# Rescheduling of one-off work in phase A: bias and ternary-weight preparation at the start, global-maximum reduction at the end (Vector and Tensor queues)

A Trainium2 kernel in raw Bass, reviewed for correctness before it was run.

## The reference

~~~python
import numpy as np
import jax
import jax.numpy as jnp
def _softmax(x, axis=-1):
    return jax.nn.softmax(x, axis=axis)
def _gelu(x):
    return jax.nn.gelu(x, approximate=True)
def _silu(x):
    return jax.nn.silu(x)
def _sigmoid(x):
    return jax.nn.sigmoid(x)
def _layernorm(x, axis=-1, eps=1e-05):
    m = jnp.mean(x, axis=axis, keepdims=True)
    v = jnp.var(x, axis=axis, keepdims=True)
    return (x - m) / jnp.sqrt(v + eps)
def _scatter_add(tgt, idx, src, axis=0):
    return tgt.at[idx].add(src)
def _segment_sum(src, seg, n):
    return jax.ops.segment_sum(src, seg, n)
kernel_name = 'mk_prb_d1_jaxref_r4_d62a74'
def setup_inputs(seed: int=0):
    np.random.seed(seed)
    _w = jnp.asarray
    def _L0_attn_setup():
        import jax, jax.numpy as jnp
        import numpy as np
        B, N, D = (4, 1024, 256)
        H, F = (16, 64)
        HD = D // H
        EPS_ATTN = 1e-08
        EPS_LN = 1e-05
        def _layernorm(x, gamma, beta):
            mu = jnp.mean(x, axis=-1, keepdims=True)
            var = jnp.var(x, axis=-1, keepdims=True)
            return (x - mu) * jax.lax.rsqrt(var + EPS_LN) * gamma + beta
        key = jax.random.key(seed)
        ks = jax.random.split(key, 10)
        def kaiming(k, shape):
            fan_in = shape[1]
            return jax.random.normal(k, shape, jnp.float32) * jnp.sqrt(2.0 / fan_in)
        pm = jax.random.normal(ks[0], (H, HD, F), jnp.float32)
        return {'x': jax.random.normal(ks[1], (B, N, D), jnp.float32), 'proj': pm, 'w_qkv': kaiming(ks[2], (3 * D, D)), 'w_out': kaiming(ks[3], (D, D)), 'b_out': jnp.zeros((D,), jnp.float32), 'gamma': jnp.ones((D,), jnp.float32), 'beta': jnp.zeros((D,), jnp.float32), 'w1': kaiming(ks[4], (4 * D, D)), 'b1': jnp.zeros((4 * D,), jnp.float32), 'w2': kaiming(ks[5], (D, 4 * D)), 'b2': jnp.zeros((D,), jnp.float32)}
    _L0_attn_in = _L0_attn_setup()
    def _L0_ffn_setup():
        import jax, jax.numpy as jnp
        import numpy as np
        LN_EPS = 0.001
        EPS = 1e-05
        QB = 128.0
        def ste_round(x):
            return x + jax.lax.stop_gradient(jnp.round(x) - x)
        key = jax.random.key(seed)
        k1, k2 = jax.random.split(key)
        x = jax.random.normal(k1, (4, 2048, 256), dtype=jnp.float32)
        weight = jax.random.normal(k2, (256, 256), dtype=jnp.float32) * 0.02
        ln_gamma = jnp.ones((256,), dtype=jnp.float32)
        ln_beta = jnp.zeros((256,), dtype=jnp.float32)
        return {'x': x, 'weight': weight, 'ln_gamma': ln_gamma, 'ln_beta': ln_beta}
    _L0_ffn_in = _L0_ffn_setup()
    _d = {'L0_attn_x': _L0_attn_in['x'], 'L0_attn_proj': _L0_attn_in['proj'], 'L0_attn_w_qkv': _L0_attn_in['w_qkv'], 'L0_attn_w_out': _L0_attn_in['w_out'], 'L0_attn_b_out': _L0_attn_in['b_out'], 'L0_attn_gamma': _L0_attn_in['gamma'], 'L0_attn_beta': _L0_attn_in['beta'], 'L0_attn_w1': _L0_attn_in['w1'], 'L0_attn_b1': _L0_attn_in['b1'], 'L0_attn_w2': _L0_attn_in['w2'], 'L0_attn_b2': _L0_attn_in['b2'], 'L0_ffn_weight': _L0_ffn_in['weight'], 'L0_ffn_ln_gamma': _L0_ffn_in['ln_gamma'], 'L0_ffn_ln_beta': _L0_ffn_in['ln_beta']}
    _x0 = _d['L0_attn_x']
    _d['L0_attn_x'] = jax.random.normal(jax.random.fold_in(jax.random.key(seed), 1), (8, 2048, 256), dtype=_x0.dtype)
    del _x0
    return _d
def reference(L0_attn_x, L0_attn_proj, L0_attn_w_qkv, L0_attn_w_out, L0_attn_b_out, L0_attn_gamma, L0_attn_beta, L0_attn_w1, L0_attn_b1, L0_attn_w2, L0_attn_b2, L0_ffn_weight, L0_ffn_ln_gamma, L0_ffn_ln_beta):
    def _L0_attn_ref(x, proj, w_qkv, w_out, b_out, gamma, beta, w1, b1, w2, b2):
        import jax, jax.numpy as jnp
        import numpy as np
        B, N, D = (4, 1024, 256)
        H, F = (16, 64)
        HD = D // H
        EPS_ATTN = 1e-08
        EPS_LN = 1e-05
        def _layernorm(x, gamma, beta):
            mu = jnp.mean(x, axis=-1, keepdims=True)
            var = jnp.var(x, axis=-1, keepdims=True)
            return (x - mu) * jax.lax.rsqrt(var + EPS_LN) * gamma + beta
        residual = x
        b, n, d = x.shape
        qkv = x @ w_qkv.T
        q, k, v = jnp.split(qkv, 3, axis=-1)
        def to_heads(t):
            return t.reshape(b, n, H, HD).transpose(0, 2, 1, 3)
        q, k, v = (to_heads(q), to_heads(k), to_heads(v))
        q_f = jax.nn.elu(jnp.einsum('bhnd,hdf->bhnf', q, proj)) + 1.0
        k_f = jax.nn.elu(jnp.einsum('bhnd,hdf->bhnf', k, proj)) + 1.0
        kv = jnp.einsum('bhnf,bhnd->bhfd', k_f, v)
        attn = jnp.einsum('bhnf,bhfd->bhnd', q_f, kv)
        k_sum = jnp.sum(k_f, axis=2)
        z = 1.0 / (jnp.einsum('bhnf,bhf->bhn', q_f, k_sum) + EPS_ATTN)
        attn = attn * z[..., None]
        attn = attn.transpose(0, 2, 1, 3).reshape(b, n, d)
        x = residual + attn @ w_out.T + b_out
        x = _layernorm(x, gamma, beta)
        h = jax.nn.gelu(x @ w1.T + b1, approximate=False)
        x = x + h @ w2.T + b2
        x = _layernorm(x, gamma, beta)
        return x
    def _L0_ffn_ref(x, weight, ln_gamma, ln_beta):
        import jax, jax.numpy as jnp
        import numpy as np
        LN_EPS = 0.001
        EPS = 1e-05
        QB = 128.0
        def ste_round(x):
            return x + jax.lax.stop_gradient(jnp.round(x) - x)
        mu = jnp.mean(x, axis=-1, keepdims=True)
        var = jnp.var(x, axis=-1, keepdims=True)
        xn = (x - mu) * jax.lax.rsqrt(var + LN_EPS) * ln_gamma + ln_beta
        beta = jnp.mean(jnp.abs(weight))
        w_q = jnp.clip(ste_round(weight / (beta + EPS)), -1.0, 1.0)
        gamma = jnp.max(jnp.abs(xn))
        xq = jnp.clip(xn * QB / gamma, -QB + EPS, QB - EPS)
        y = jnp.einsum('bsd,du->bsu', xq, w_q)
        return y * (gamma * beta / QB)
    x = L0_attn_x
    xn = _layernorm(x, axis=-1)
    x = x + _L0_attn_ref(xn, L0_attn_proj, L0_attn_w_qkv, L0_attn_w_out, L0_attn_b_out, L0_attn_gamma, L0_attn_beta, L0_attn_w1, L0_attn_b1, L0_attn_w2, L0_attn_b2) + _L0_ffn_ref(xn, L0_ffn_weight, L0_ffn_ln_gamma, L0_ffn_ln_beta)
    return x
_drawn_inputs = setup_inputs
def setup_inputs(seed=0):
    import zlib
    import numpy as np
    out = dict(_drawn_inputs(seed))
    spreads = {'L0_attn_b_out': (0.0, 0.1),
     'L0_attn_gamma': (1.0, 0.2),
     'L0_attn_beta': (0.0, 0.1),
     'L0_attn_b1': (0.0, 0.1),
     'L0_attn_b2': (0.0, 0.1),
     'L0_ffn_ln_gamma': (1.0, 0.6),
     'L0_ffn_ln_beta': (0.0, 0.73)}
    factors = {'L0_attn_proj': 8.607}
    for name, (base, spread) in spreads.items():
        noise = np.random.default_rng([zlib.crc32(name.encode()), seed]).standard_normal(out[name].shape)
        drawn = base * np.exp(spread * noise) if base else spread * noise
        out[name] = jnp.asarray(drawn.astype(out[name].dtype))
    for name, factor in factors.items():
        out[name] = (out[name] * factor).astype(out[name].dtype)
    return out
~~~

## The kernel before

This version passed the check below.

Parts that the change does not touch are left out, as marked.

~~~python
from contextlib import ExitStack
import concourse.bass as bass
from concourse import mybir
F32 = mybir.dt.float32
F32R = mybir.dt.float32r
F16 = mybir.dt.float16
ALU = mybir.AluOpType
ACT = mybir.ActivationFunctionType
AX_X = mybir.AxisListType.X
P = 128
B, N, D = 8, 2048, 256
H, HD, F = 16, 16, 64
FF = 4 * D
TILES = 4
GT = TILES * P
GPB = N // GT
GROUPS = B * GPB
KD = D // P
HC = H * F // P
FC = FF // P
VW = HD + 1
CW = 2 * VW
KVW = HC * CW
PAIR = 2 * 512
EPS_LN = 1e-5
EPS_ATTN = 1e-8
EPS_FFN_LN = 1e-3
EPS_FFN = 1e-5
QB = 128.0
CLIP = QB - EPS_FFN
PASSES = (0, 0), (0, 1), (1, 0)
PAIR_D = 2 * HD
STACK = len(PASSES) * PAIR_D
W_SCALE = 2.0 ** 6
KV_SCALE = 1.0 / N
# ... lines 36 to 39 left out
def dma_nth(b, u):
    return b * (16 * GPB // 2) + 16 * ((u - u % 2) // 2 + 1)
def over_groups(eng, step, lead, last=GPB):
    for u in range(-lead, GPB):
        step(0, u)
# ... lines 45 to 49 left out
def linear_attention_block(nc, x, proj, w_qkv, w_out, b_out, gamma, beta, w1, b1, w2, b2,
# ... lines 51 to 53 left out
    with ExitStack() as ctx:
        def sb(name, shape, dt=F32):
            return ctx.enter_context(nc.sbuf_tensor(name, shape, dt))
        def sem(name):
            return ctx.enter_context(nc.semaphore(name))
        ps = ctx.enter_context(nc.psum_tensor("ps", [P, 8, 512], F32))
# ... lines 60 to 83 left out
        q_parts = nc.dram_tensor("q_parts", [GROUPS, 2, KD * P, GT], F16).ap()
# ... lines 85 to 127 left out
        QUERY_PAIRS = (2, 0, 3, 2)
# ... lines 129 to 198 left out
        WEIGHT_SLOTS = (0, 1, 2, 3, 0, 1)
# ... lines 200 to 224 left out
        def _(sp):
# ... lines 226 to 256 left out
            for dst, src in ((gamma_row, gamma), (beta_row, beta), (bout_row, b_out), (b2_row, b2)):
                sp.dma_start(dst[:], src.partition_broadcast(P)).then_inc(ld_rows, 16)
            over_groups(sp, load_a, 3)
            load_a(B - 1, GPB)
            sp.wait_ge(xnT_mm, GROUPS)
# ... lines 262 to 268 left out
            def move_b(b, u):
# ... lines 270 to 294 left out
                if exists(b, u + 1):
                    transpose_parts(b, u + 1, n1_parts, nT, n1_hi, n1_lo, nT_moved)
            over_groups(sp, move_b, 3)
            move_b(B - 1, GPB)
            for s in stored:
                sp.wait_ge(s, 16 * GROUPS // 2)
        @block.gpsimd
        def _(pool):
# ... lines 303 to 318 left out
            def norm_a(b, u):
# ... lines 320 to 349 left out
                low(u, 1)
            over_groups(pool, norm_a, 4)
            norm_a(B - 1, GPB)
            pool.wait_ge(z_used, GROUPS)
            pool.wait_ge(xnT_mm, GROUPS)
            def step_b(b, u):
# ... lines 356 to 395 left out
                if exists(b, u + 3):
# ... lines 397 to 403 left out
                    last.then_inc(xnb_ready, 1)
            over_groups(pool, step_b, 3)
            step_b(B - 1, GPB)
        @block.scalar
        def _(act):
# ... lines 409 to 425 left out
            act.copy(proj_stack[0:STACK], raw_stack[0:STACK]).then_inc(stack_hi, 1)
            def step_a(b, u):
                def high(w, t):
                    if exists(b, w):
# ... lines 430 to 480 left out
                queries_high(1)
            over_groups(act, step_a, 4)
            step_a(B - 1, GPB)
            def step_b(b, u):
                def hidden_units(p):
# ... lines 486 to 530 left out
                    hidden_units(2)
                if exists(b, u + 1):
                    k = (u + 1) % 2
                    act.wait_ge(xnb_ready, nth(b, u + 1))
                    if exists(b, u):
                        act.wait_ge(zs_lo, nth(b, u))
                    for t in range(TILES):
                        last = act.activation(z[:, t, :], xin[:, k, t, :], ACT.Copy, scale=stat[:, k, 4 + t:5 + t])
                    last.then_inc(zb_ready, 1)
                if exists(b, u):
                    hidden_units(3)
                if exists(b, u + 2):
                    query_exp(0)
                    query_exp(1)
                    query_exp(2)
                    query_high(0)
                if exists(b, u + 1):
                    act.wait_ge(n1_ready, nth(b, u + 1))
                    if exists(b, u):
                        act.wait_ge(w1_mm, nth(b, u, 4, 4))
                    act.copy(parts_by_tiles(n1_parts[0]), by_chunks(n1)).then_inc(n1_hi, 1)
                if exists(b, u + 2):
                    query_exp(3)
                    query_high(1)
                    query_high(2)
                    query_high(3)
                if exists(b, u + 1):
                    act.wait_ge(zT_mm, nth(b, u + 1))
                    act.wait_ge(scales_ready, 1)
                    if exists(b, u):
                        act.wait_ge(zs_lo, nth(b, u))
                    for c in range(KD):
                        last = act.activation(zq[:, c, :], ps[:, 6 + c, :], ACT.Identity, bias=bz[:, c:c + 1], scale=gz[:, c:c + 1])
                    last.then_inc(zq_affine, 1)
            over_groups(act, step_b, 3)
            step_b(B - 1, GPB)
        @block.vector
        def _(dve):
            def hold():
                dve.sem_inc(dve_held, 1)
            dve.memset(x2[:], 0.0).then_inc(proj_zero, 1)
            dve.memset(kv_mask[:], 0.0).then_inc(mask_zero, 1)
            dve.wait_ge(mask_zero, 1)
            mask_c = kv_mask[:].rearrange("p (c w) -> p c w", w=CW)
            dve.memset(mask_c[0:F, :, 0:VW], KV_SCALE).then_inc(mask_ready, 1)
            dve.memset(mask_c[F:P, :, VW:CW], KV_SCALE).then_inc(mask_ready, 1)
            def low_parts(n, done):
                dve.wait_ge(wT_hi, done)
                for (lo, src), (hi, _) in zip(weight_parts(n, 1), weight_parts(n, 0)):
                    if hi.dtype == F16:
                        last = dve.scalar_tensor_tensor(lo, src, W_SCALE, hi, ALU.mult, ALU.subtract)
                    else:
                        last = dve.tensor_tensor(lo, src, hi.bitcast(F32), ALU.subtract)
                last.then_inc(wT_lo, 1)
            def other_weights():
                dve.wait_ge(wT_hi, 5)
                for c in range(KD):
                    last = dve.scalar_tensor_tensor(w1s[1][:, c, :], w1T[:, c, :], gamma_col[:, c:c + 1],
                                                    w1s[0][:, c, :], ALU.mult, ALU.subtract)
                last.then_inc(wT_lo, 1)
                dve.wait_ge(stack_hi, 1)
                low_rows = slice(STACK - PAIR_D, STACK)
                dve.tensor_tensor(proj_stack[low_rows], raw_stack[low_rows], proj_stack[low_rows], ALU.subtract).then_inc(stack_lo, 1)
                dve.wait_ge(b1_mm, 1)
                dve.wait_ge(ld_cols, 16 * 5)
                dve.scalar_tensor_tensor(b1_col[:], ps[:, 4, 0:FC], 1.0 / W_SCALE, b1_col[:], ALU.mult, ALU.add).then_inc(b1_done, 1)
                dve.wait_ge(ld_rows, 16 * 4)
                dve.tensor_tensor(b2_row[:], b2_row[:], beta_row[:], ALU.add).then_inc(w_chain, 1)
                dve.wait_ge(w_sum, 1)
                dve.tensor_scalar(w_mean, ps[:, 5, 0:1], 1.0 / (D * D), None, ALU.mult).then_inc(w_chain, 1)
                dve.wait_ge(w_chain, 2)
                dve.tensor_scalar(w_half, w_mean, EPS_FFN, 0.5, ALU.add, ALU.mult).then_inc(w_chain, 1)
                dve.tensor_scalar(y_scale, w_mean, 1.0 / QB, None, ALU.mult).then_inc(w_chain, 1)
                dve.wait_ge(w_chain, 3)
                dve.tensor_scalar(w_minus_half, w_half, -1.0, None, ALU.mult).then_inc(w_chain, 1)
                flat_ffn = raw_ffn.rearrange("p k u -> p (k u)")
                dve.tensor_scalar(tern_a, flat_ffn, w_half, None, ALU.is_gt).then_inc(w_chain, 1)
                dve.wait_ge(w_chain, 6)
                dve.tensor_scalar(tern_b, flat_ffn, w_minus_half, None, ALU.is_lt).then_inc(w_chain, 1)
                dve.wait_ge(w_chain, 7)
                dve.tensor_tensor(ternary[:].rearrange("p k u -> p (k u)"), tern_a, tern_b, ALU.subtract).then_inc(tern_done, 1)
            def moments(b, u, src, bn_t, mv_t, bn_s, mv_s):
                for t in range(TILES):
                    last = dve.bn_stats(bn_t[:, t, :], src[:, t, :])
                last.then_inc(bn_s, 1)
                dve.wait_ge(bn_s, nth(b, u))
                hold()
                for t in range(TILES):
                    last = dve.bn_aggr(mv_t[:, t, :], bn_t[:, t, :])
                last.then_inc(mv_s, 1)
                dve.wait_ge(mv_s, nth(b, u))
            def step_a(b, u, meanwhile=None):
                def extremes(best, op, done):
                    if exists(b, u + 2):
                        dve.wait_ge(z_ready, nth(b, u + 2))
                        if exists(b, u + 1):
                            dve.wait_ge(done, nth(b, u + 1))
                        else:
                            dve.wait_ge(zinit, 2)
                        dve.tensor_tensor(best, best, z[:], op).then_inc(done, 1)
                def feature_sum(t):
                    if exists(b, u):
                        dve.wait_ge(kf_exp, nth(b, u, t + 1, 4))
                        dve.scalar_tensor_tensor(key_feat[t], pair_flat(1 + t % 2), 0.0, key_feat[t],
                                                 ALU.max, ALU.add).then_inc(kf_ready, 1)
                def values_low(i):
                    if exists(b, u + 1):
                        k = (u + 1) % 2
                        dve.wait_ge(v_hi, nth(b, u + 1, i + 1, 2))
                        dve.tensor_tensor(head_values(1, k, i), ps[:, 7, :].rearrange("p (h e) -> p h e", e=HD), head_values(0, k, i),
                                          ALU.subtract).then_inc(v_ready, 1)
                def queries_low(i):
                    if exists(b, u + 2):
                        dve.wait_ge(q_hi, nth(b, u + 2, i + 1, 2))
                        dve.tensor_tensor(qT[1][:, i, :], ps[:, (0, 7)[i], :], qT[0][:, i, :], ALU.subtract).then_inc(q_lo, 1)
                ahead = exists(b, u + 4)
                k = u % 2
                if exists(b, u + 2):
# ... lines 649 to 652 left out
                extremes(zmax, ALU.max, zmax_done)
                if meanwhile:
                    meanwhile()
                feature_sum(1)
                if exists(b, u + 2):
# ... lines 658 to 663 left out
                if batch_ends:
                    dve.wait_ge(kv_mm, nth(b, u - 1, 4, 4))
                    dve.wait_ge(mask_ready, 2)
                    dve.tensor_tensor(kv_new, ps[:, 6, 0:KVW], kv_mask[:], ALU.mult).then_inc(kv_new_done, 1)
                if ahead:
                    dve.wait_ge(x_loaded[k], dma_nth(b, u + 4))
                    for t in range(TILES):
                        last = dve.bn_stats(bn[:, t, :], xin[:, k, t, :])
                    last.then_inc(bn_done, 1)
                feature_sum(2)
                if ahead:
                    dve.wait_ge(bn_done, nth(b, u + 4))
                    hold()
                    for t in range(TILES):
                        last = dve.bn_aggr(mv[:, t, :], bn[:, t, :])
                    last.then_inc(mv_done, 1)
                if batch_ends:
                    saved = kv_cols(b + u // GPB - 1)
                    dve.wait_ge(kv_new_done, b + u // GPB)
                    dve.tensor_copy(saved[:, 0:KVW], kv_new).then_inc(kv_hi, 1)
                queries_low(0)
                if ahead:
                    dve.wait_ge(mv_done, nth(b, u + 4))
                    if exists(b, u + 2):
                        dve.wait_ge(stat_saved, nth(b, u + 2))
                    dve.tensor_scalar(stat[:, k, 8:12], mv[:, :, 0], -1.0, None, ALU.mult)
                    if exists(b, u + 3):
                        dve.wait_ge(std_ready, nth(b, u + 3))
                    dve.tensor_scalar(pw[:, 0:TILES], mv[:, :, 1], EPS_LN, None, ALU.add).then_inc(ve_done, 1)
                if ahead:
                    dve.wait_ge(ve_done, nth(b, u + 4))
                    dve.reciprocal(inv[:], pw[:, 0:TILES]).then_inc(inv_done, 1)
                if batch_ends:
                    dve.wait_ge(kv_hi, b + u // GPB)
                    dve.tensor_tensor(saved[:, KVW:2 * KVW], kv_new, saved[:, 0:KVW], ALU.subtract).then_inc(kv_saved, 1)
                feature_sum(3)
                if ahead:
                    dve.wait_ge(inv_done, nth(b, u + 4))
                    dve.tensor_tensor(inv[:], inv[:], mv[:, :, 1], ALU.mult).then_inc(ratio_done, 1)
                queries_low(1)
                if ahead:
                    dve.wait_ge(ratio_done, nth(b, u + 4))
                    dve.tensor_scalar(pw[:, TILES:8], inv[:], EPS_FFN_LN, None, ALU.add).then_inc(pw_ready, 1)
                if exists(b, u):
                    dve.wait_ge(kf_ready, nth(b, u, 4, 4))
                    if exists(b, u - 1):
                        dve.wait_ge(kv_mm, nth(b, u - 1, 4, 4))
                    dve.tensor_copy(key_fs[0][:, 3, :], key_feat[3]).then_inc(kf_hi_dve, 1)
            low_parts(0, 1)
            low_parts(1, 2)
            step_a(0, -4)
            low_parts(4, 3)
            low_parts(5, 4)
            step_a(0, -3)
            step_a(0, -2, other_weights)
            over_groups(dve, step_a, 1, GPB - 2)
            dve.wait_ge(zmax_done, GROUPS)
            dve.wait_ge(z_used, GROUPS)
            zf = [zmax.rearrange("p t d -> p (t d)"), zmin.rearrange("p t d -> p (t d)")]
            for step, width in enumerate((2 * D, D)):
                for a, op in zip(zf, (ALU.max, ALU.min)):
                    last = dve.tensor_tensor(a[:, 0:width], a[:, 0:width], a[:, width:2 * width], op)
                    last.then_inc(zm_part if step == 0 else zmT_in, 1)
                dve.wait_ge(zm_part, 2)
            step_a(B - 1, GPB - 2)
            dve.wait_ge(zmT_mm, 1)
            dve.tensor_reduce(zext[:, 0:2], ps[:, 0, 0:256].rearrange("p (k n) -> p k n", k=2), AX_X, ALU.max)
            dve.tensor_reduce(zext[:, 2:4], ps[:, 0, 256:512].rearrange("p (k n) -> p k n", k=2), AX_X, ALU.min).then_inc(zext_done, 1)
            dve.wait_ge(zext_done, 1)
            for i in range(2):
                last = dve.tensor_tensor(zext[:, 2 * i:2 * i + 2], zext[:, 2 * i:2 * i + 2], lng_col[:], ALU.mult)
            last.then_inc(g_chain, 1)
            dve.wait_ge(g_chain, 1)
            for i in range(2):
                last = dve.tensor_tensor(zext[:, 2 * i:2 * i + 2], zext[:, 2 * i:2 * i + 2], lnb_col[:], ALU.add)
            last.then_inc(g_chain, 1)
            dve.wait_ge(g_chain, 2)
            dve.tensor_scalar(zabs, zext, -1.0, None, ALU.mult).then_inc(g_chain, 1)
            dve.wait_ge(g_chain, 3)
            dve.tensor_tensor(zabs, zabs, zext, ALU.max).then_inc(g_chain, 1)
            dve.wait_ge(g_chain, 4)
            dve.tensor_reduce(zpart, zabs, AX_X, ALU.max).then_inc(zm_done, 1)
            step_a(B - 1, GPB - 1)
            dve.wait_ge(zpart_mm, 1)
            dve.tensor_reduce(small[0:1, 21:22], ps[0:1, 1, 0:P], AX_X, ALU.max).then_inc(g_one, 1)
            dve.wait_ge(g_all, 1)
            dve.tensor_copy(gmax, ps[:, 0, 0:1]).then_inc(g_chain, 1)
            dve.wait_ge(g_chain, 5)
            dve.reciprocal(qscale, gmax).then_inc(g_chain, 1)
            dve.tensor_tensor(y_scale, y_scale, gmax, ALU.mult).then_inc(scales_y, 1)
            dve.wait_ge(g_chain, 6)
            dve.tensor_scalar(gz, lng_col[:], qscale, QB, ALU.mult, ALU.mult)
            dve.tensor_scalar(bz, lnb_col[:], qscale, QB, ALU.mult, ALU.mult).then_inc(scales_ready, 1)
            step_a(B - 1, GPB)
            def flat(a):
                return a.rearrange("p t d -> p (t d)")
            def step_b(b, u):
                def query_sum(p):
                    dve.wait_ge(qf_exp, nth(b, u + 2, p + 1, 4))
                    dve.scalar_tensor_tensor(query_feat[p], pair_flat(QUERY_PAIRS[p]), 0.0, query_feat[p],
                                             ALU.max, ALU.add).then_inc(qf_ready, 1)
                def query_low(p):
                    dve.wait_ge(qf_hi, nth(b, u + 2, p + 1, 4))
                    dve.tensor_tensor(flat(query_fs[1][:, 2 * p:2 * p + 2, :]), query_feat[p],
                                      flat(query_fs[0][:, 2 * p:2 * p + 2, :]), ALU.subtract).then_inc(qf_lo_dve, 1)
                if exists(b, u + 1):
                    for n, a in enumerate((1, 0)):
                        dve.wait_ge(at_mm, nth(b, u + 1, n + 1, 2))
                        sums = ps[:, 4 + 2 * a:6 + 2 * a, 0:KVW].rearrange("p t (h e) -> p t h e", e=VW)
                        r = rden[:, 2 * a:2 * a + 2, :]
                        dve.tensor_scalar(r, sums[:, :, :, HD], EPS_ATTN * KV_SCALE, None, ALU.add).then_inc(den_done, 1)
                        dve.wait_ge(den_done, nth(b, u + 1, n + 1, 2))
                        dve.reciprocal(r, r).then_inc(rden_done, 1)
                        dve.wait_ge(rden_done, nth(b, u + 1, n + 1, 2))
                        dve.tensor_tensor(attn[:, 2 * a:2 * a + 2, :].rearrange("p t (h e) -> p t h e", e=HD),
                                          sums[:, :, :, 0:HD], r.unsqueeze(3).broadcast_to([P, 2, H, HD]),
                                          ALU.mult).then_inc(at_ready, 1)
                if exists(b, u - 1):
                    k = (u - 1) % 2
                    dve.wait_ge(x2_sum, nth(b, u - 1))
                    moments(b, u - 1, x2, bn2, mv2, bn2_done, mv2_done)
                    if exists(b, u - 2):
                        dve.wait_ge(rs2_ready, nth(b, u - 2))
                    dve.tensor_scalar(ve2[:], mv2[:, :, 1], EPS_LN, None, ALU.add).then_inc(ve2_ready, 1)
                if exists(b, u + 1):
                    dve.wait_ge(at_hi, nth(b, u + 1))
                    dve.tensor_tensor(parts_by_tiles(at_parts[1]), by_chunks(attn), parts_by_tiles(at_parts[0]),
                                      ALU.subtract).then_inc(at_lo, 1)
                if exists(b, u - 1):
                    for t in range(TILES):
                        last = dve.scalar_tensor_tensor(x2[:, t, :], x2[:, t, :], mv2[:, t, 0:1], gamma_row[:],
                                                        ALU.subtract, ALU.mult)
                    last.then_inc(x2_scaled, 1)
                    dve.wait_ge(x2_scaled, nth(b, u - 1))
                    dve.wait_ge(rs2_ready, nth(b, u - 1))
                    dve.wait_ge(acc_ready, nth(b, u - 1))
                    for t in range(TILES):
                        last = dve.scalar_tensor_tensor(xres[:, k, t, :], x2[:, t, :], rs2[:, t:t + 1], xres[:, k, t, :],
                                                        ALU.mult, ALU.add)
                    last.then_inc(out_ready, 1)
                if exists(b, u):
                    k = u % 2
                    dve.wait_ge(y_mm, nth(b, u))
                    dve.wait_ge(xb_ready, nth(b, u))
                    dve.scalar_tensor_tensor(flat(xres[:, k]), pair_flat(0), y_scale, flat(xres[:, k]),
                                             ALU.mult, ALU.add).then_inc(acc_ready, 1)
                if exists(b, u):
                    dve.wait_ge(h_hi, nth(b, u, 4, 4))
# ... lines 812 to 819 left out
                if exists(b, u + 1):
# ... lines 821 to 830 left out
                    if exists(b, u):
                        dve.wait_ge(rs1_ready, nth(b, u))
                    dve.tensor_scalar(ve1[:], mv1[:, :, 1], EPS_LN, None, ALU.add).then_inc(ve1_ready, 1)
                if exists(b, u + 2):
                    query_sum(0)
# ... lines 836 to 856 left out
                        dve.tensor_copy(kv_cur, kv_cols(b + (u + 2) // GPB)).then_inc(kv_ready, 1)
                if exists(b, u + 3):
                    k = (u + 3) % 2
                    if exists(b, u + 1):
                        dve.wait_ge(zb_ready, nth(b, u + 1))
                    dve.tensor_copy(stat[:, k, :], stat_cols(b, u + 3)).then_inc(stat_got, 1)
                if exists(b, u):
                    dve.wait_ge(w2_mm, nth(b, u, 4, 4))
                    dve.wait_ge(res2_ready, nth(b, u))
                    if exists(b, u - 1):
                        dve.wait_ge(out_ready, nth(b, u - 1))
                    if exists(b, u + 2):
                        dve.wait_ge(qf_lo_pool, nth(b, u + 2, 2, 2))
                    dve.tensor_tensor(flat(x2), pair_flat(1), flat(res2), ALU.add).then_inc(x2_sum, 1)
                if exists(b, u + 1):
                    dve.wait_ge(zq_affine, nth(b, u + 1))
                    dve.tensor_scalar(zq, zq, CLIP, -CLIP, ALU.min, ALU.max).then_inc(zq_clipped, 1)
                    dve.wait_ge(zq_clipped, nth(b, u + 1))
                    if exists(b, u):
                        dve.wait_ge(y_mm, nth(b, u))
                    dve.tensor_copy(zs[0][:], zq).then_inc(zs_hi, 1)
            over_groups(dve, step_b, 3)
            step_b(B - 1, GPB)
        @block.tensor
        def _(pe):
            pe.wait_ge(consts_set, 4)
            done = 0
            for n, s in enumerate(WEIGHT_SLOTS):
                if n == 0:
                    pe.wait_ge(ld_qkv, 32)
                if n == 2:
                    pe.wait_ge(ld_w1, 16)
                if n == 4:
                    pe.wait_ge(ld_w2, 16)
                    pe.wait_ge(wT_lo, 2)
                for col, src in weight_blocks(n):
                    last = pe.transpose(pair_flat(s)[:, col:col + P], src, ident[:])
                last.then_inc(wT_mm, 1)
            def other_sums():
                pe.wait_ge(w1_plain, 2)
                pe.wait_ge(ld_cols, 16 * 5)
                for c in range(FC):
                    for d in range(KD):
                        last = pe.matmul(ps[:, 4, c:c + 1], w1T[:, d, c * P:(c + 1) * P], beta_col[:, d:d + 1],
                                         start=(c == 0 and d == 0), stop=(c == FC - 1 and d == KD - 1), skip_group_check=True)
                last.then_inc(b1_mm, 1)
                pe.wait_ge(w_abs, 1)
                pe.matmul(ps[:, 5, 0:1], ones[:], colsum, start=True, stop=True).then_inc(w_sum, 1)
            pe.wait_ge(wT_lo, 4)
            def transposes(dst, src):
                for c in range(KD):
                    for t in range(TILES):
                        last = pe.transpose(dst[:, c, tile_cols(t)], src[:, t, tile_cols(c)], ident[:])
                return last
            def step_a(b, u):
                def key_features(t):
                    if not exists(b, u):
                        return
                    if t == 0:
                        pe.wait_ge(k_stacked, nth(b, u, 192, 192))
                    if t >= 2:
                        pe.wait_ge(kf_ready, nth(b, u, t - 1, 4))
                    elif exists(b, u - 1):
                        pe.wait_ge(kf_ready, nth(b, u - 1, t + 3, 4))
                    for c in range(HC):
                        last = pe.matmul(pair_flat(1 + t % 2)[:, c * P:(c + 1) * P], k_stack[u % 4][0:STACK, c, tile_cols(t)],
                                         proj_stack[0:STACK, c, :], start=True, stop=True)
                    last.then_inc(kf_mm, 1)
                def values(i):
                    if not exists(b, u + 1):
                        return
                    pe.wait_ge(xnT_lo, nth(b, u + 1))
                    if i == 1:
                        pe.wait_ge(v_ready, nth(b, u + 1, 1, 2))
                    else:
                        pe.wait_ge(q_lo, nth(b, u + 1, 2, 2))
                    rows = xnTs[(u + 1) % 2]
                    for t in range(2):
                        last = three_passes(pe, ps[:, 7, t * D:(t + 1) * D], columns(rows, tile_cols(2 * i + t)),
                                            columns(wv, slice(None)), range(KD))
                    last.then_inc(v_mm, 1)
                def queries(i):
                    if not exists(b, u + 2):
                        return
                    if i == 0:
                        pe.wait_ge(kT_lo, nth(b, u + 2))
                    elif exists(b, u + 1):
                        pe.wait_ge(v_ready, nth(b, u + 1, 2, 2))
                    three_passes(pe, ps[:, (0, 7)[i], :], columns(wq, tile_cols(i)), columns(xnTs[u % 2], slice(None)),
                                 range(KD)).then_inc(q_mm, 1)
                def sums(w, i):
                    if not exists(b, w):
                        return
                    pe.wait_ge(kf_lo, nth(b, w, i + 1, 4))
                    if i % 2 == 0:
                        pe.wait_ge(v_ready, nth(b, w, i // 2 + 1, 2))
                    if i == 0 and w % GPB == 0 and exists(b, w - 1):
                        pe.wait_ge(kv_new_done, b + w // GPB)
                    for c in range(HC):
                        first = w % GPB == 0 and i == 0 and c == 0
                        end = w % GPB == GPB - 1 and i == TILES - 1 and c == HC - 1
                        for n, (f, v) in enumerate(PASSES):
                            last = pe.matmul(ps[:, 6, c * CW:(c + 1) * CW], key_fs[f][:, i, c * P:(c + 1) * P],
                                             vals[:, v, w % 2, i, c * CW:(c + 1) * CW], start=first and n == 0,
                                             stop=end and n == len(PASSES) - 1, skip_group_check=True)
                    last.then_inc(kv_mm, 1)
                key_features(0)
                if exists(b, u + 2):
                    pe.wait_ge(xn_ready, nth(b, u + 2))
                    if exists(b, u + 1):
                        pe.wait_ge(q_lo, nth(b, u + 1, 1, 2))
                    transposes(pair(0), xin[:, u % 2]).then_inc(xnT_mm, 1)
                sums(u - 1, 1)
                key_features(1)
                values(0)
                sums(u - 1, 2)
                if exists(b, u + 2):
                    pe.wait_ge(xnT_lo, nth(b, u + 2))
                    for m in range(KD):
                        last = three_passes(pe, ps[:, m, :], columns(wk, tile_cols(m)), columns(xnTs[u % 2], slice(None)), range(KD))
                    last.then_inc(kT_mm, 1)
                key_features(2)
                values(1)
                sums(u - 1, 3)
                queries(0)
                key_features(3)
                sums(u, 0)
                queries(1)
            other_sums()
            step_a(0, -2)
            step_a(0, -1)
            pe.wait_ge(stack_lo, 1)
            pe.wait_ge(b1_done, 1)
            pe.wait_ge(w_chain, 2)
            over_groups(pe, step_a, 0, GPB - 1)
            pe.wait_ge(zmT_in, 2)
            pe.wait_ge(q_lo, 2 * GROUPS)
            for n, a in enumerate((zmax, zmin)):
                for c in range(KD):
                    col = (n * KD + c) * P
                    last = pe.transpose(ps[:, 0, col:col + P], a.rearrange("p t d -> p (t d)")[:, c * P:(c + 1) * P], ident[:])
            last.then_inc(zmT_mm, 1)
            step_a(B - 1, GPB - 1)
            pe.wait_ge(zm_done, 1)
            pe.transpose(ps[0:1, 1, 0:P], zpart, ident[:]).then_inc(zpart_mm, 1)
            pe.wait_ge(g_one, 1)
            pe.matmul(ps[:, 0, 0:1], ones[0:1, :], small[0:1, 21:22], start=True, stop=True).then_inc(g_all, 1)
            step_a(B - 1, GPB)
            def step_b(b, u):
                def query_features(p):
                    if not exists(b, u + 2):
                        return
                    if p == 0:
                        pe.wait_ge(q_loaded, nth(b, u + 2, 48, 48))
                        if exists(b, u + 1):
                            pe.wait_ge(at_ready, nth(b, u + 1, 2, 2))
                    elif p == 1:
                        if exists(b, u):
                            pe.wait_ge(acc_ready, nth(b, u))
                        elif exists(b, u + 1):
                            pe.wait_ge(qf_ready, nth(b, u + 1, 2, 4))
                    elif p == 2:
                        if exists(b, u + 1):
                            pe.wait_ge(x1_sum, nth(b, u + 1))
                    else:
                        pe.wait_ge(qf_ready, nth(b, u + 2, 1, 4))
                    for a in range(2):
                        c = 2 * p + a
                        last = pe.matmul(ps[:, 2 * QUERY_PAIRS[p] + a, :], proj_stack[0:STACK, c, :], q_stack[0:STACK, c, :],
                                         start=True, stop=True)
                    last.then_inc(qf_mm, 1)
                def hidden_units(p):
                    if p == 0:
                        pe.wait_ge(nT_moved, nth(b, u, 32, 32))
                        if exists(b, u + 1):
                            pe.wait_ge(qf_ready, nth(b, u + 1, 2, 4))
                        else:
                            pe.wait_ge(acc_ready, nth(b, u - 1))
                    elif p == 1:
                        if exists(b, u - 1):
                            pe.wait_ge(x2_sum, nth(b, u - 1))
                    else:
                        pe.wait_ge(gelu_done, nth(b, u, p - 1, 4))
                    for a in range(2):
                        c = 2 * p + a
                        last = three_passes(pe, ps[:, 2 * (p % 2) + a, :], columns(w1s, tile_cols(c)),
                                            columns(nT, slice(None)), range(KD))
                    last.then_inc(w1_mm, 1)
                def out_tile(t):
                    if not exists(b, u):
                        return
                    if t == 0:
                        pe.wait_ge(gelu_done, nth(b, u, 4, 4))
                        pe.wait_ge(h_lo, nth(b, u, 3, 3))
                    for part in range(2):
                        if t == 0 and part == 1:
                            pe.wait_ge(h_lo_dve, nth(b, u))
                        last = three_passes(pe, pair_flat(1)[:, t * D:(t + 1) * D], columns(hid, tile_cols(t)),
                                            columns(w2s, slice(None)), (range(FC - 2), range(FC - 2, FC))[part],
                                            first=part == 0, last=part == 1)
                    last.then_inc(w2_mm, 1)
                if exists(b, u):
# ... lines 1059 to 1088 left out
                if exists(b, u + 1):
                    pe.wait_ge(aT_moved, nth(b, u + 1, 32, 32))
                    for t in range(TILES):
                        last = three_passes(pe, pair_flat(3)[:, t * D:(t + 1) * D], columns(aT, tile_cols(t)),
                                            columns(wo, slice(None)), range(KD))
                    last.then_inc(wo_mm, 1)
                query_features(1)
# ... lines 1096 to 1110 left out
            pe.wait_ge(tern_done, 1)
            over_groups(pe, step_b, 3)
            step_b(B - 1, GPB)
_INS = ['L0_attn_x', 'L0_attn_proj', 'L0_attn_w_qkv', 'L0_attn_w_out', 'L0_attn_b_out', 'L0_attn_gamma', 'L0_attn_beta',
        'L0_attn_w1', 'L0_attn_b1', 'L0_attn_w2', 'L0_attn_b2', 'L0_ffn_weight', 'L0_ffn_ln_gamma', 'L0_ffn_ln_beta']
_OUTS = [((B, N, D), 'float32')]
def kernel(**inputs):
# ... lines 1118 to 1123 left out
    for name in _INS:
        a = _np.ascontiguousarray(inputs[name])
        arrays[f"in_{name}_dram"] = a
        args.append(nc.dram_tensor(f"in_{name}_dram", a.shape, _mybir.dt.from_np(a.dtype), kind="ExternalInput").ap())
    for i, (shape, dtype) in enumerate(_OUTS):
        dt = _mybir.dt.from_np(_np.dtype(dtype))
        args.append(nc.dram_tensor(f"out_{i}_dram", shape, dt, kind="ExternalOutput").ap())
# ... lines 1131 to 1135 left out
~~~

## The change

The change takes one-off work off the critical path at both ends of phase A. At the start, the Tensor engine runs `other_sums` inside `step_a(0, -2)`, after the first key projection. The Vector engine keeps the low weight parts in that step as `other_parts` and does the bias and ternary work one step later. At the end, the Tensor queue runs the last `step_a(B - 1, GPB)` before its `g_one` wait and the Vector queue runs it before its `g_all` wait, so the last key-value sums do not wait for the global maximum.

~~~diff
--- before.py
+++ after.py
@@ -581,17 +581,18 @@
                         last = dve.scalar_tensor_tensor(lo, src, W_SCALE, hi, ALU.mult, ALU.subtract)
                     else:
                         last = dve.tensor_tensor(lo, src, hi.bitcast(F32), ALU.subtract)
                 last.then_inc(wT_lo, 1)
-            def other_weights():
+            def other_parts():
                 dve.wait_ge(wT_hi, 5)
                 for c in range(KD):
                     last = dve.scalar_tensor_tensor(w1s[1][:, c, :], w1T[:, c, :], gamma_col[:, c:c + 1],
                                                     w1s[0][:, c, :], ALU.mult, ALU.subtract)
                 last.then_inc(wT_lo, 1)
                 dve.wait_ge(stack_hi, 1)
                 low_rows = slice(STACK - PAIR_D, STACK)
                 dve.tensor_tensor(proj_stack[low_rows], raw_stack[low_rows], proj_stack[low_rows], ALU.subtract).then_inc(stack_lo, 1)
+            def other_weights():
                 dve.wait_ge(b1_mm, 1)
                 dve.wait_ge(ld_cols, 16 * 5)
                 dve.scalar_tensor_tensor(b1_col[:], ps[:, 4, 0:FC], 1.0 / W_SCALE, b1_col[:], ALU.mult, ALU.add).then_inc(b1_done, 1)
                 dve.wait_ge(ld_rows, 16 * 4)
@@ -714,10 +715,11 @@
             step_a(0, -4)
             low_parts(4, 3)
             low_parts(5, 4)
             step_a(0, -3)
-            step_a(0, -2, other_weights)
-            over_groups(dve, step_a, 1, GPB - 2)
+            step_a(0, -2, other_parts)
+            step_a(0, -1, other_weights)
+            over_groups(dve, step_a, 0, GPB - 2)
             dve.wait_ge(zmax_done, GROUPS)
             dve.wait_ge(z_used, GROUPS)
             zf = [zmax.rearrange("p t d -> p (t d)"), zmin.rearrange("p t d -> p (t d)")]
             for step, width in enumerate((2 * D, D)):
@@ -745,17 +747,17 @@
             dve.tensor_reduce(zpart, zabs, AX_X, ALU.max).then_inc(zm_done, 1)
             step_a(B - 1, GPB - 1)
             dve.wait_ge(zpart_mm, 1)
             dve.tensor_reduce(small[0:1, 21:22], ps[0:1, 1, 0:P], AX_X, ALU.max).then_inc(g_one, 1)
+            step_a(B - 1, GPB)
             dve.wait_ge(g_all, 1)
             dve.tensor_copy(gmax, ps[:, 0, 0:1]).then_inc(g_chain, 1)
             dve.wait_ge(g_chain, 5)
             dve.reciprocal(qscale, gmax).then_inc(g_chain, 1)
             dve.tensor_tensor(y_scale, y_scale, gmax, ALU.mult).then_inc(scales_y, 1)
             dve.wait_ge(g_chain, 6)
             dve.tensor_scalar(gz, lng_col[:], qscale, QB, ALU.mult, ALU.mult)
             dve.tensor_scalar(bz, lnb_col[:], qscale, QB, ALU.mult, ALU.mult).then_inc(scales_ready, 1)
-            step_a(B - 1, GPB)
             def flat(a):
                 return a.rearrange("p t d -> p (t d)")
             def step_b(b, u):
                 def query_sum(p):
@@ -907,9 +909,9 @@
                 for c in range(KD):
                     for t in range(TILES):
                         last = pe.transpose(dst[:, c, tile_cols(t)], src[:, t, tile_cols(c)], ident[:])
                 return last
-            def step_a(b, u):
+            def step_a(b, u, meanwhile=None):
                 def key_features(t):
                     if not exists(b, u):
                         return
                     if t == 0:
@@ -974,17 +976,18 @@
                     pe.wait_ge(xnT_lo, nth(b, u + 2))
                     for m in range(KD):
                         last = three_passes(pe, ps[:, m, :], columns(wk, tile_cols(m)), columns(xnTs[u % 2], slice(None)), range(KD))
                     last.then_inc(kT_mm, 1)
+                if meanwhile:
+                    meanwhile()
                 key_features(2)
                 values(1)
                 sums(u - 1, 3)
                 queries(0)
                 key_features(3)
                 sums(u, 0)
                 queries(1)
-            other_sums()
-            step_a(0, -2)
+            step_a(0, -2, other_sums)
             step_a(0, -1)
             pe.wait_ge(stack_lo, 1)
             pe.wait_ge(b1_done, 1)
             pe.wait_ge(w_chain, 2)
@@ -998,11 +1001,11 @@
             last.then_inc(zmT_mm, 1)
             step_a(B - 1, GPB - 1)
             pe.wait_ge(zm_done, 1)
             pe.transpose(ps[0:1, 1, 0:P], zpart, ident[:]).then_inc(zpart_mm, 1)
+            step_a(B - 1, GPB)
             pe.wait_ge(g_one, 1)
             pe.matmul(ps[:, 0, 0:1], ones[0:1, :], small[0:1, 21:22], start=True, stop=True).then_inc(g_all, 1)
-            step_a(B - 1, GPB)
             def step_b(b, u):
                 def query_features(p):
                     if not exists(b, u + 2):
                         return
~~~

## The check

The check is the build for the chip, then a run in the instruction-level simulator with its race detector on. The run must end, and the outputs must be finite and agree with the reference within bounds. The ways it can end:

A. it passes
B. a data race: two accesses to the same memory (SBUF, PSUM or DRAM) that nothing orders, a PSUM bank conflict among them
C. a semaphore race: a wait that different increments can meet, or an increment or clear that is not ordered with a wait and can change what the wait sees
D. deadlock or hang: instructions wait on each other for ever, whether the build finds the cycle, the simulator stops, or the run times out
E. NaN or inf turns up in an output or on the way
F. wrong values: finite, but they differ from the reference by more than the check allows
G. a read of memory that was never written or still holds another tile's data, or an access out of bounds
H. the build refuses the kernel: no space, an operand or instruction that the hardware rules do not allow, or a check of the builder such as low-precision accumulation
I. the chip stops the program with an error

## The review, before the run

**Start, Tensor queue.** `other_sums` writes banks 4 and 5. Weight slot 2 used the same banks, and `pe.wait_ge(w1_plain, 2)` still precedes the first matmul. At u = -2 and u = -1, `key_features` returns at once because groups -2 and -1 do not exist. The other matmuls there use banks 0, 1 and 7. Before banks 4 and 5 are next written, by `key_features(1)` at u = 0, the queue still waits for `b1_done` 1 and `w_chain` 2. Those cover the Vector reads of `ps[:, 4, 0:FC]` and `ps[:, 5, 0:1]`.

**Start, deadlock.**
- Vector now waits for `b1_mm` and `w_sum` in `step_a(0, -1)`.
- Tensor reaches them after `xnT_lo` 1, which Vector must supply from `step_a(0, -2)`.
- `w1_plain`, `ld_cols` and `w_abs` were already met before any phase-A matmul in the old version, so none depends on the new position.
- `queries(0)` at u = -2 waits for `kT_lo` 1. Vector can supply it because `other_parts` needs only `wT_hi` 5 and `stack_hi` 1.
- No cycle was found.

**Start, counts.** `wT_lo` still reaches 5, `stack_lo` 1 and `b1_done` 1, and the `w_chain` order is unchanged. `over_groups(dve, step_a, 0, GPB - 2)` starts at u = 0, and the explicit -4 to -1 calls cover the rest once each.

**Start, scratch reuse.** `raw_ffn`, `tern_a`, `tern_b` and perhaps `w1T` look like views of larger tiles, and the definitions are not shown. Their last reads move later. The ternary work should still precede Vector's `kT_lo` 2, which `queries(0)` at u = -1 waits for. Writes caused by `key_features` of group 0 are therefore ordered after it. Only a view over a buffer filled earlier, such as `k_stack[0]` or `xnTs[1]`, would break.

**End, deadlock.** Tensor's `step_a(B - 1, GPB)` contains only `sums(31, 1..3)`, waiting for `kf_lo` 126 to 128 and `v_ready` 64. Vector's contains only the `batch_ends` work, waiting for `kv_mm` 128. Neither needs `g_all`. Vector issues `g_one` before it enters, and Tensor issues `zpart_mm` before it enters. Both finish.

**End, values.** The sums use bank 6 and the maximum uses banks 0 and 1, so the `start=True` matmul clears no live sum. The `g_chain` counts 5 and 6 keep their meaning. `scales_ready` still precedes the scaled use in `zq`.

**Least trusted place: bank 0 after `g_all`.**
- Vector copies `gmax` from `ps[:, 0, 0:1]`.
- Tensor goes on to `step_b(0, -2)`, where `QUERY_PAIRS[1]` is 0, so `query_features(1)` writes banks 0 and 1.
- For the first group that branch has no wait, because groups -2 and -1 do not exist. `query_features(0)` waits only for `q_loaded` 48.
- The Trainium skill's PSUM page says accesses by two engines must be guarded per bank and quadrant.
- In the old order the `kv_new` read of bank 6 came after the `gmax` copy. One guard on `kv_new_done` or `kv_saved` would have covered both banks. In the new order such a guard comes before the copy and leaves bank 0 open.
- A guard on `scales_y`, `scales_ready` or `stat_got` still covers bank 0.
- `scales_y` has its own semaphore but no waiter in the visible code. The `acc_ready` block, which uses `y_scale`, does not wait for it. That points to a hidden wait, plausibly on the Tensor queue beside `pe.wait_ge(tern_done, 1)`.
- The visible lines do not settle this.

**Other points.** Shapes, dtypes and operand forms are unchanged, so a build refusal or a numeric change is unlikely.

Chances: A 0.56, B 0.31, C 0.02, D 0.03, E 0.01, F 0.03, G 0.02, H 0.01, I 0.01.

Forecast: A

## The result

The version failed with a data race.

~~~text
PsumBankConflict: PSUM bank conflict (core 0): PE WRITE(ps) and the earlier DVE READ(ps) both use PSUM bank 0, partitions 0-31, and nothing orders them: the earlier instruction is DVE instruction #925 and engine PE is only synchronized with DVE instructions through #924. Two engines may not access one 2048-byte PSUM bank within the same 32-partition quadrant at the same time, reads included and whether or not their bytes overlap (here partitions 0-127 on DVE and 0-127 on PE): the bank is one single-ported RAM per partition and the hardware does not arbitrate. On trn2 the NEFF runs to completion and NRT reports TRAINIUM_NC_ERROR_TYPE_PSUM_COLLISION (NRT_EXEC_COMPLETED_WITH_ERR, code 1004), a colliding read can return corrupted data and a colliding Activation or DVE write is mostly dropped; measured for every pairing of a PE write, an Activation read or write and a DVE read or write in one block, clean across quadrants and across banks. Order the two with a semaphore wait, or put them on different banks. (neuron-cc's scheduler fences such pairs, in a pass concourse does not run; Tile serializes the accesses to each PSUM bank.)
Prior Instruction I-4211 : DVE TensorCopy wait:S[g_all]>=1 out=[dt.float32@small_set+3:[[32, 128], [1, 1]]] in=[dt.float32@ps_set:[[4096, 128], [1, 1]]]  update:S[g_chain]++1
Current Instruction I-8084 :  PE Matmult out=[dt.float32@ps_set:[[4096, 128], [1, 512]]] in=[dt.float16@q_stack_set+1024:[[4096, 96], [1, 512]], dt.float16@proj_stack_set+256:[[1024, 96], [1, 128]]] start_tensor_calc=True stop_tensor_calc=True tile_size=(128, 128) tile_position=(0, 0) 
~~~

## The repair

A later version passed the same check. Against the failing version:

~~~diff
--- before.py
+++ after.py
@@ -1012,18 +1012,20 @@
                     if p == 0:
                         pe.wait_ge(q_loaded, nth(b, u + 2, 48, 48))
                         if exists(b, u + 1):
                             pe.wait_ge(at_ready, nth(b, u + 1, 2, 2))
                     elif p == 1:
                         if exists(b, u):
                             pe.wait_ge(acc_ready, nth(b, u))
                         elif exists(b, u + 1):
                             pe.wait_ge(qf_ready, nth(b, u + 1, 2, 4))
+                        else:
+                            pe.wait_ge(g_chain, 5)
                     elif p == 2:
                         if exists(b, u + 1):
                             pe.wait_ge(x1_sum, nth(b, u + 1))
                     else:
                         pe.wait_ge(qf_ready, nth(b, u + 2, 1, 4))
                     for a in range(2):
                         c = 2 * p + a
                         last = pe.matmul(ps[:, 2 * QUERY_PAIRS[p] + a, :], proj_stack[0:STACK, c, :], q_stack[0:STACK, c, :],
                                          start=True, stop=True)
~~~

## Why

**The fault.** `QUERY_PAIRS = (2, 0, 3, 2)` sends `query_features(1)` to pair 0, which is banks 0 and 1. Its branch in `step_b` waits for `acc_ready` if `exists(b, u)` and for `qf_ready` if `exists(b, u + 1)`. On the first trip with work, u = -2, neither group exists, so the branch waits for nothing.

The last earlier user of bank 0 in the visible code is the Vector read `dve.tensor_copy(gmax, ps[:, 0, 0:1]).then_inc(g_chain, 1)`. Nothing in that branch names it.

The tool's operands identify the pair:
- The prior instruction is that copy: it waits for `g_all`, reads one column of `ps`, and updates `g_chain`.
- The current one reads `q_stack` at +1024 (2 × 512) and `proj_stack` at +256 (2 × 128). So c = 2, which is p = 1, a = 0.
- Later trips wait for increments that Vector makes after the copy, so only u = -2 fits.

The Matmult writes 512 columns from the start of bank 0, so it also overwrites the very word the copy reads.

**Why the change exposed it.** Before, Vector's queue held the `gmax` copy first and `step_a(B - 1, GPB)` later. Any Tensor wait that reached Vector's work in that last step also covered the copy.

Now Vector issues `g_one`, then `step_a(B - 1, GPB)`, then the copy. The same wait stops just short of it. This matches the message: PE is synchronized through #924 and the copy is #925.

In the visible code the last Vector instruction of that step is the subtraction that increments `kv_saved`. It is probably #924, given that `batch_ends` holds there; the line defining it is left out. Which Tensor wait, direct or through another engine, reaches #924 is not shown.

The Tensor queue does wait for `g_one` before the `g_all` matmul. That covers Vector's work through the reduction, which precedes both the last step and the copy.

**The repair.** It adds an `else` to that branch with `pe.wait_ge(g_chain, 5)`. The `g_chain` increments are:
1. the `lng_col` multiply
2. the `lnb_col` add
3. the `zabs` scale
4. the `zabs` max
5. the `gmax` copy
6. the reciprocal, which Vector issues only after its own wait for 5

A value of 5 therefore means the copy has completed. The `else` is reached only at u = -2: at u = -3 the function returns, and from u = -1 on `exists(b, u + 1)` or `exists(b, u)` holds until there is no group left.

It cannot deadlock. On the Tensor queue the `g_all` matmul comes before this wait, and on Vector the copy waits only for `g_all` and that queue's earlier work.

The second matmul of the pair writes bank 1. Its Vector reader, the `g_one` reduction, was already covered by `pe.wait_ge(g_one, 1)`.

The wait orders the read before the write, so this is a cure and not a way to quiet the detector. The repair has no other changed line, and the repaired version passed. The early-phase split into `other_parts` and `other_weights` and the move of `other_sums` were kept, so they are not the cause.

**Not settled.** The evidence does not show whether `scales_y` is waited for, only that no such wait ordered this write. It also does not show how often the two accesses would overlap in time. Restoring the old Vector order should also close the gap; not run.

## On a chip

Yes, if the two accesses meet in time. By the Trainium skill's PSUM page, a TensorE write and a VectorE read in one bank and quadrant raise a collision error (status 1004) and the read can return wrong data. By the code, a write that lands first without colliding also replaces the maximum that `qscale` and `y_scale` are made from.

## The review in hindsight

The review found the fault and then chose another letter. Under "Least trusted place" it named the `gmax` copy, the bank 0 write by `query_features(1)`, the missing wait for the first group, and the reordering that leaves a guard on `kv_saved` short of the copy.

The step that went wrong is "That points to a hidden wait, plausibly on the Tensor queue beside `pe.wait_ge(tern_done, 1)`". An unseen waiter on `scales_y` was taken as likely cover for bank 0. That semaphore signals that `y_scale` is ready, and in the visible code `y_scale` is next used in the `acc_ready` block, after `y_mm`. A wait serving that use need not come before `query_features(1)`.

The visible branch was stronger evidence. Each later trip has its own wait for a Vector reader of pair 0, and the first trip has none, so its safety rested on a wait placed for some other purpose. The review had also shown that the change moved the copy behind the work named by one candidate for such a wait, a guard on `kv_new_done` or `kv_saved`. Those two findings together pointed to B.

## What to carry to other kernels

When a block moves within an engine's queue, list the accesses it has moved ahead of. A wait on an increment carried by a Vector instruction can also order accesses that came earlier in Vector's queue, so a reorder can silently drop an access that was covered only by position. Check the first trip of a pipelined loop separately: where its usual guards are skipped, look for what orders the other engines' last accesses to each PSUM bank in the previous phase before the new access. Check this by bank and quadrant, reads included.
